# A change to a kernel

A Trainium2 kernel in raw Bass. Each change is traced through the code before it is run; then its result is given, and at the end why.

## The inputs

From the reference program:

~~~python
kernel_name = 'mk_gps_d1_gnn_r8_0f00c7'
~~~

The reference program's inputs, by name, type and shape:

~~~text
x: float32 [1250, 512]
src: int32 [20000]
dst: int32 [20000]
L0_gnn_W: float32 [512, 512]
L0_gnn_b: float32 [512]
L0_mix_Wq: float32 [512, 512]
L0_mix_bq: float32 [512]
L0_mix_Wk: float32 [512, 512]
L0_mix_bk: float32 [512]
L0_mix_Wv: float32 [512, 512]
L0_mix_bv: float32 [512]
L0_mix_Wo: float32 [512, 512]
L0_mix_bo: float32 [512]
L0_ffn_Wq: float32 [512, 512]
L0_ffn_Wgate: float32 [512, 4]
L0_ffn_Wk: float32 [512, 512]
L0_ffn_Wv: float32 [512, 512]
L0_ffn_Wb: float32 [512, 8]
L0_ffn_Wa: float32 [512, 8]
L0_ffn_A_log: float32 [8]
L0_ffn_dt_bias: float32 [8]
L0_ffn_Wg: float32 [512, 512]
L0_ffn_o_norm_weight: float32 [64]
L0_ffn_Wo: float32 [512, 512]
~~~

## The kernel

This version passes the check below. Parts that the changes do not touch are left out, as marked.

~~~python
# ... lines 1 to 3 stand in the diff
import numpy as np
N, D, H, DH = 1250, 512, 8, 64
P = 125
NT = N // P
KC = D // 128
NE = 20000
EPP = NE // P
E = 4
SLOTS = 2 * N
CL = 64
SCH = 2 * CL
NSC = -(-SLOTS // SCH)
PSLOTS = NSC * SCH
NCK = 2 * NSC
HB = H // 2
HW2 = HB * DH
QKV = 3 * HW2
WB = 4
SC = 9
NB = 2 * NT
SW = NB * SC
PLACES = SC * 128
UC = 16
LB = NT // 2
GROUPS = ((0, 5), (5, 10), (0, 4), (4, 8), (8, 10))
XR = 112
GAMMA_AT = 7
EARLY = 5
LATE = 7
LAST_ROWS = ((8, 0), (8, 1), (9, 0), (9, 1), (8, 2), (9, 2))
FEATURE_ORDER = [(t, w) for t in range(2, NT - 2) for w in range(3)] + list(LAST_ROWS)
DECAY_AT = (9, 0)
ROOTS_BEHIND = {(2, 2): 0, (3, 0): 1, (3, 2): 2, **{(t, 0): t - 1 for t in range(4, NT)}, (8, 2): 9}
DUMP = 3 * 2 * NT
MAXR = -(-NE // PLACES)
ROUND_STEPS = 10
RB = EPP // UC
FILLS = 8
OW = 126
HN = N // 2
LEVELS = 5
FLIP = 3
SEGS = [(0, 4), (4, 4), (8, 2)]
SB = 4
SR = 3
NEXT_ROWS = {2: (5, 6), 3: (7, 8), 4: (9,)}
SORT_FROM = 5
SORT_KV = 16
UNITS = KC * len(SEGS)
G_FLOOR = -110.0
BIAS_STEPS = 10
def consts():
    i = np.arange(P)
    lt = (i[:, None] < i[None, :]).astype(np.float32)
    r = np.arange(128) % CL
    row, col = r[:, None], np.arange(CL)[None, :]
    eye = (row == col).astype(np.float32)
    parts = [eye]
    for lv in range(LEVELS):
        s = 1 << lv
        off = (row // (2 * s) == col // (2 * s)) & (row // s % 2 == 1) & (col // s % 2 == 0)
        if lv >= FLIP:
# ... lines 66 to 79 left out
def gps_layer(nc, d, out):
# ... lines 81 to 85 left out
    with ctx:
# ... lines 87 to 98 left out
        with nc.sbuf_tensor("cnt_r", [128, NT * N], f32r) as cnt_r:
# ... lines 100 to 135 left out
        tB = sb("tB", [128, 2, D])
# ... lines 137 to 195 left out
        c_pos = sb("c_pos", [P, 2, NT])
        c_w = sb("c_w", [P, 2, NT])
        c_m = sb("c_m", [P, 2, NT])
        c_f = sb("c_f", [P, 2, NT])
        c_t = sb("c_t", [P, 2, NT])
        sp_t = sb("sp_t", [P, 4, NT])
        posi = sb("posi", [128, 2, NT], i32)
        gb = sb("gb", [128, NT, 2, 2 * H])
        nrm = sb("nrm", [128, 4, 2 * H])
        bet = sb("bet", [128, NCK, HB])
        bdec = sb("bdec", [128, NCK, HB])
        gtot = sb("gtot", [128, NCK, HB])
        stepT = sb("stepT", [128, 3, CL])
        headT = sb("headT", [128, 3, CL])
        gamT = sb("gamT", [128, 3, CL])
        pairs16 = sb("pairs16", [128, CL], f16)
        zpad = zeros16[0:PSLOTS - SLOTS, :].bitcast(f32)
        state = sb("state", [128, 2, HB, DH])
        sdec = big[:, 18 * D:18 * D + HW2].rearrange("p (j e) -> p j e", e=DH)
        xTu = xT[:, :, :].rearrange("p k n -> p (k n)")
        Wu = W[:, 0:4, :, :].rearrange("p w k n -> p (w k n)")
        def unit(buf, n):
            return buf[:, n * D:(n + 1) * D].rearrange("p (a n) -> p a n", n=CL)
        def half_unit(buf, n):
            return buf[:, n * D // 2:(n + 1) * D // 2].bitcast(f16).rearrange("p (a n) -> p a n", n=CL)
        tAu, tBu, tCu = (t[:, :, :].rearrange("p a n -> p (a n)") for t in (tA, tB, tC))
        ot = [big[:, s * D:(s + 1) * D].rearrange("p (c n) -> p c n", c=2) for s in range(2)]
        xnu = xn[:, :, :].rearrange("p a n -> p (a n)")
        arow = [unit(rows_all, s) for s in range(2)]
        grow = [unit(rows_all, 2 + s) for s in range(2)]
        EBS = [unit(rows_all, 4 + s) for s in range(2)]
        EB = [unit(xnu, s) for s in range(2)]
        qkn = [big[:, (10 + 2 * s) * D:(12 + 2 * s) * D] for s in range(2)]
        kp = [unit(big, 14 + s) for s in range(2)]
        vp = [unit(big, 16 + s) for s in range(2)]
        kqF = [buf[:, n * D:(n + 2) * D].rearrange("p (a w n) -> p a w n", w=2, n=CL) for buf, n in ((big, 22), (xTu, 0))]
        kF, qF = ([f[:, :, w, :] for f in kqF] for w in range(2))
        kG = [[unit(xTu, 2 + 2 * p + s) for s in range(2)] for p in range(2)]
        AT = [unit(big, 21), xTu[:, 3 * (N + 3) + 1:3 * (N + 3) + 1 + D].rearrange("p (a n) -> p a n", n=CL)]
        kD = [[unit(Wu, 2 * p + s) for s in range(2)] for p in range(2)]
        qG = [[unit(Wu, 4 + 2 * p + s) for s in range(2)] for p in range(2)]
        PT = [[unit(Wu, 8 + 2 * p + s) for s in range(2)] for p in range(2)]
        TF = [[unit(big, 8 + 11 * p + s) for s in range(2)] for p in range(2)]
        lateT = [gbp[:, :, :].rearrange("p c n -> p (c n)"), iota[:, :].bitcast(f32)] + [xT[:, k, LATE * P:N] for k in (2, 3)]
        T0, TT, RES = (unit(big, 2 + n) for n in range(3))
        RES16, FIX16 = (half_unit(big, 4 + n) for n in range(2))
        AT16 = [half_unit(tAu, s) for s in range(2)]
        B16 = [[half_unit(tAu, 2 + s) for s in range(2)], [half_unit(big, 14 + s) for s in range(2)]]
        TM = [tBu[:, s * D:(s + 1) * D].bitcast(f16).rearrange("p (a w n) -> p a w n", w=2, n=CL) for s in range(2)]
        TT16, MT16 = ([m[:, :, w, :] for m in TM] for w in range(2))
        yv = [tCu[:, c * HW2:(c + 1) * HW2].rearrange("p (j e) -> p j e", e=DH) for c in range(2)]
        zt = [tCu[:, D + c * HW2:D + (c + 1) * HW2].rearrange("p (j e) -> p j e", e=DH) for c in range(2)]
        MB, TB, TTB, DA, DB = (0, 1), (2, 4), (3, 5), 6, 7
        bank = ctx.enter_context(nc.psum_tensor("bank", [128, 8, 512], f32))
        S = {n: sem(n) for n in (
            "consts_loaded", "ident_loaded", "edges_loaded", "bias_loaded", "small_loaded",
            "eps_added", "rstd_done", "xn_done", "xT_psum", "xT_done", "iota_loaded",
            "k_psum", "relu_step", "k_exp", "k_done", "v_psum", "v_done", "kv_psum", "kv_done", "bq_ready",
            "q_psum", "q_exp", "q_done", "den_psum", "den_done", "den_stored", "share_loaded", "q_scaled", "ks_ready", "fold_psum", "fold_done",
            "h_psum", "h_done", "mix_psum", "mix_done", "filled", "onehots_done", "cells_done", "sort_oh", "sort_used", "sorted", "rounds_done", "off_psum", "round_step", "scalars", "onehots_used", "count_done", "counted", "loops_added", "deg_psum", "deg_rows_loaded", "pool_added", "deg_final", "dinv_done", "hs_done", "agg_psum", "agg_sum", "agg_done",
            "logit_psum", "gate_step", "gate_exp", "pos_psum", "pos_ready",
            "f_psum", "f_act", "ss_done", "rn_done", "rows_done",
# ... lines 258 to 264 stand in the diff
            "weighed", "mixed", "squared", "f_ms", "rooted", "f_gated", "fT_psum",
            "fT_done", "y_psum", "y_done", "ln_table", "gb_scattered", "first_scattered", "rest_scattered", "vec_order")}
        W_loaded = [sem(f"W{i}_loaded") for i in range(5)]
        gathered = [sem(f"gathered{b}") for b in range(4)]
        out_stored = [sem(f"out_stored{b}") for b in range(2)]
        arow_loaded, grow_loaded, qk_loaded, kp_loaded, vp_loaded, o_stored = (
            [sem(f"{n}{s}") for s in range(2)] for n in ("arow_loaded", "grow_loaded", "qk_loaded", "kp_loaded", "vp_loaded", "o_stored"))
        x_loaded = [sem(f"x_loaded{g}") for g in range(2)]
        block = ctx.enter_context(nc.Block())
        class Step:
            def __init__(self, eng, s, base=0):
                self.eng, self.s, self.n, self.base = eng, s, 0, base
            def __call__(self, ins):
                self.n += 1
                ins.then_inc(self.s, 1)
                self.eng.wait_ge(self.s, self.base + self.n)
        def tt3(ap):
            return ap.rearrange("p (h e) -> p h e", e=DH)
        def bc(ap, n):
            return ap.unsqueeze(2).broadcast_to([ap.shape[0], ap.shape[1], n])
        def bm(ap, n):
            return ap.unsqueeze(1).broadcast_to([ap.shape[0], n, ap.shape[1]])
        def level_count(u, lv):
            return (LEVELS - 1) * u + lv
        def m_count(u, lv):
            return (FLIP - 1) * u + lv
        def b_count(u, lv):
            return (2 * LEVELS - FLIP - 1) * u + lv + max(lv - FLIP + 1, 0)
        def feature_count(t, w):
            if w == 3:
                return 3 * NT + t + 1 if t else 7
            return 3 * (NT - 2) + 2 + LAST_ROWS.index((t, w)) if t >= NT - 2 else 3 * t + w + (1 if t < 2 else 2)
        def feature_bank(t, w):
            return (5, 2, 3, 4)[t % 4] if w == 3 else 2 + w
        def head_bank(t):
            return (DA, DB)[t - EARLY]
        def settled(eng):
            eng.wait_ge(S["filled"], FILLS)
        def got(t, c):
            return big[:, (2 + 2 * t + c) * D:(3 + 2 * t + c) * D]
        def row_tile(t):
            return big[:, t % 8 * 3 * D:(t % 8 + 1) * 3 * D]
        def sort_after_q(u):
            return SORT_KV * (NT - SORT_FROM) + SB * min(2 * u, 8 + u)
        def aggregated(t):
            return rows_all[0:P, (t - 4) * D:(t - 3) * D] if t >= 4 else (tB, tC)[t // 2][0:P, t % 2, :]
        def last_sum(dve, V, t):
            dve.wait_ge(S["y_psum"], t + 1)
            if t >= 2:
                dve.wait_ge(out_stored[t % 2], 32 * (t // 2))
            V.tensor_tensor(tC[0:P, t % 2, :], bank[0:P, 6 + t % 2, :], x_all[:, t, :], ALU.add).then_inc(S["y_done"], 1)
        @block.sync
        def _(sp):
            for n, name in enumerate(("src", "dst")):
                sp.dma_start(ei[:, n, :], d[name].rearrange("(p j) -> p j", p=P)).then_inc(S["edges_loaded"], 16)
            def load_x(t):
                for p0, p1 in ((0, XR), (XR, P)):
                    sp.dma_start(x_all[p0:p1, t, :], d["x"][t * P + p0:t * P + p1, :]).then_inc(x_loaded[t // LB], 16)
            for t in range(LB):
                load_x(t)
            sp.dma_start(ident[:, :], d["ident"]).then_inc(S["ident_loaded"], 16)
            sp.dma_start(LT[:, :], d["tri"]).then_inc(S["ident_loaded"], 16)
# ... lines 327 to 353 left out
            for s in range(NT):
                sp.wait_ge(S["count_done"], 2 * s + 2)
                sp.dma_start(deg_rows[s:s + 1, :], cnt_r[P:OW, s * N:(s + 1) * N].bitcast(f32)).then_inc(S["deg_rows_loaded"], 16)
            sp.wait_ge(S["mix_psum"], NT)
            sp.wait_ge(S["deg_psum"], 1)
            for n, name in enumerate(("L0_ffn_Wq", "L0_ffn_Wk", "L0_ffn_Wv", "L0_ffn_Wg", "L0_ffn_Wo")):
                sp.dma_start(W[:, n], d[name].rearrange("(k p) n -> p k n", p=128)).then_inc(W_loaded[n], 16)
            sp.wait_ge(S["filled"], FILLS)
            pads = qkv_slots[SLOTS:PSLOTS, :]
            for b in range(6):
                sp.dma_start(pads[:, b * HW2:(b + 1) * HW2], zpad[:, :]).then_inc(S["slot_rows_written"], 16)
            sp.dma_start(gb_slots[SLOTS:PSLOTS, :], zpad[:, 0:2 * H]).then_inc(S["slot_rows_written"], 16)
            for b in range(2):
                sp.dma_start(o_slots[PSLOTS:PSLOTS + DUMP, b * HW2:(b + 1) * HW2], zpad[:, :]).then_inc(S["slot_rows_written"], 16)
            sp.wait_ge(S["slot_rows_written"], 16 * 9)
            sp.wait_ge(S["gb_scattered"], 16 * 2 * NT)
            for b in range(2):
                q = slice(CL * b, CL * b + CL)
                sp.dma_start(gbp[q, :, :], gb_slots[0:PSLOTS, :].rearrange("(c p) n -> p c n", p=CL)).then_inc(S["gb_loaded"], 16)
            sp.wait_ge(S["rows_made"], 2)
            for rws, tile in ((step_rows, stepT), (gam_rows, gamT)):
                sp.dma_start(rws[0:256, :].rearrange("(g p) n -> p g n", p=128), tile[:, 0:2, :]).then_inc(S["slot_rows_written"], 16)
                sp.dma_start(rws[256:NCK * H, :], tile[0:64, 2, :]).then_inc(S["slot_rows_written"], 16)
            sp.wait_ge(S["slot_rows_written"], 16 * 9 + 64)
            def load_rows(dst, rws, u, loaded):
                per = rws.rearrange("(u c b j) n -> u b c (j n)", c=2, b=2, j=HB)
                for b in range(2):
                    sp.dma_start(dst[CL * b:CL * b + CL, :, :].rearrange("p (c j) n -> p c (j n)", c=2),
                                 per[u, b].partition_broadcast(CL)).then_inc(loaded, 16)
            def load_kp(u, c):
                per = qkv_slots[0:PSLOTS, D:2 * D].rearrange("(u c p) (j b n) -> u b p c j n", c=2, p=CL, b=2, n=DH)
                if u < NSC:
                    for b in range(2):
                        sp.dma_start(kp[u % 2][CL * b:CL * b + CL, c * HB:(c + 1) * HB, :], per[u, b][:, c]).then_inc(kp_loaded[u % 2], 16)
            def load_vp(u):
                per = qkv_slots[0:PSLOTS, 2 * D:3 * D].rearrange("(u c p) (b n) -> u b p c n", c=2, p=CL, b=2)
                for b in range(2):
                    sp.dma_start(vp[u % 2][CL * b:CL * b + CL, :, :].rearrange("p (c j) n -> p c (j n)", c=2),
                                 per[u, b]).then_inc(vp_loaded[u % 2], 16)
            def load_qk(u, w):
                sp.dma_start(qkn[u % 2][:, w * D:(w + 1) * D], qkv_slots[u * SCH:(u + 1) * SCH, w * D:(w + 1) * D]).then_inc(qk_loaded[u % 2], 16)
            def store_o(u):
                sp.wait_ge(S["o_done"], 2 * u + 2)
                per = o_slots[0:PSLOTS, :].rearrange("(u c p) (b n) -> u b p c n", c=2, p=CL, b=2)
                for b in range(2):
                    sp.dma_start(per[u, b], ot[u % 2][CL * b:CL * b + CL, :, :]).then_inc(o_stored[u % 2], 16)
            for s in range(2):
                load_rows(arow[s], step_rows, s, arow_loaded[s])
            for s in range(2):
                load_rows(grow[s], gam_rows, s, grow_loaded[s])
            sp.wait_ge(S["first_scattered"], 64)
            sp.wait_ge(S["rest_scattered"], 32 * (NT - 2))
            for s in range(2):
                for w in (1, 0):
                    load_qk(s, w)
            for c in range(2):
                load_kp(0, c)
            for h in range(NSC + 3):
                if h + 2 < NSC:
                    sp.wait_ge(S["eb_done"], h + 1)
                    sp.wait_ge(S["kk_psum"], h + 1)
# ... lines 415 to 421 stand in the diff
                if h + 2 < NSC:
                    sp.wait_ge(S["m_psum"], m_count(h, 1))
                    load_qk(h + 2, 0)
                if 1 <= h < NSC - 1:
                    sp.wait_ge(S["kd_done"], h)
                if 2 <= h < NSC - 1:
                    sp.wait_ge(S["s_psum"], 2 * h - 3)
                load_kp(h + 1, 0)
                if 1 <= h < NSC - 1:
                    sp.wait_ge(S["uu_psum"], h)
                load_kp(h + 1, 1)
                if h < NSC:
                    if h >= 2:
                        sp.wait_ge(S["y_ready"], 2 * h - 2)
                    load_vp(h)
                if h + 2 < NSC:
                    sp.wait_ge(S["qg_done"], h + 1)
                    load_rows(grow[h % 2], gam_rows, h + 2, grow_loaded[h % 2])
            for t in range(NT):
                sp.wait_ge(S["y_done"], t + 1)
                for p0, p1 in ((0, XR), (XR, P)):
                    sp.dma_start(out[t * P + p0:t * P + p1, :], tC[p0:p1, t % 2, :]).then_inc(out_stored[t % 2], 16)
            for b in range(2):
                sp.wait_ge(out_stored[b], 32 * NT // 2)
            for s in range(2):
                sp.wait_ge(o_stored[s], 16 * NSC)
        @block.tensor
        def _(pe):
            mm = nc.tensor.matmul
            pe.wait_ge(S["ident_loaded"], 80)
            pe.wait_ge(S["filled"], FILLS)
            def transpose_row(n, t):
                i = n * NT + t
                pe.wait_ge(S["xn_done"], i + 1)
                if i >= 2:
                    pe.wait_ge(S["xT_done"], i - 1)
                for k in range(KC):
                    last = nc.tensor.transpose(bank[:, 6 + t % 2, k * P:(k + 1) * P],
                                               (xn[0:P, t % 2, :] if n else hs[:, t, :])[:, k * 128:(k + 1) * 128], ident[0:P, 0:P])
                last.then_inc(S["xT_psum"], 1)
            def project(dst, t, w, between=None, bias=None):
                for k in range(KC):
                    last = mm(dst, xT[:, k, t * P:(t + 1) * P], W[:, w, k, :], start=(k == 0), stop=(k == KC - 1 and bias is None))
                    if between is not None:
                        between(k)
                if bias is not None:
                    pe.wait_ge(S["filled"], FILLS + 1 + BIAS_STEPS)
                    last = mm(dst, third16[:, 0:P], bias, start=False, stop=True)
                return last
            def sort_step(i):
                pe.wait_ge(S["sort_oh"], i + 1)
                mm(bank[:, 7, 0:2 * SW], oh_row[:, i // SB % SR, i % SB, :], oh_col[:, i % (SR * SB), :, :].rearrange("p a n -> p (a n)"), start=False, stop=True,
                   skip_group_check=True).then_inc(S["sort_used"], 1)
            def count_step(g, j):
                i, b0 = g * SC + j, g % 3 * 2
                if j == 0:
                    if g == 2:
                        pe.wait_ge(S["mix_done"], 7)
                    if g >= 3:
                        pe.wait_ge(S["count_done"], g - 2)
                pe.wait_ge(S["onehots_done"], i + 1)
# ... lines 483 to 700 left out
            project_rows(1, 2)
            pe.wait_ge(W_loaded[3], 32)
            pe.wait_ge(S["gate_exp"], 1)
            project_rows(0, 3)
            pe.wait_ge(S["gate_step"], 1)
            mm(bank[0:P, 1, 0:E * NT], LT[:, :], sel[:, :, :].rearrange("p e t -> p (e t)"), start=True, stop=True)
            mm(bank[0:P, 1, 64:64 + E * NT], onesq[:, :], sel[:, :, :].rearrange("p e t -> p (e t)"),
               start=True, stop=True).then_inc(S["pos_psum"], 1)
            def decay_sums():
                pe.wait_ge(S["gb_ready"], 1)
                for g in range(3):
                    c0, c1 = 16 * g, min(16 * g + 16, NCK)
                    last = nc.tensor.transpose(bank[0:(c1 - c0) * H, 6, g * CL:(g + 1) * CL], gbg[0:CL, c0 * H:c1 * H], ident[0:CL, 0:CL])
                last.then_inc(S["decay_psum"], 1)
                mm(bank[:, 7, 0:NCK * H], later, gbg[:, :], start=True, stop=True)
                mm(bank[:, 0, 0:NCK * H], alike, gbg[:, :], start=True, stop=True).then_inc(S["decay_psum"], 1)
            for t, w in FEATURE_ORDER:
                project_rows(t, w)
                if (t, w) == DECAY_AT:
                    decay_sums()
            for t in range(1, EARLY):
                project_rows(t, 3)
            pe.wait_ge(S["f_act"], feature_count(EARLY - 1, 3))
            pe.wait_ge(S["decay_exp"], 1)
            def products(b0, lhsT, rhs, start=lambda a: True):
                for a in range(8):
                    for b in range(2):
                        q = slice(CL * b, CL * b + CL)
                        last = mm(bank[q, b0, a * CL:(a + 1) * CL], lhsT[q, a, :], rhs[q, a, :], start=start(a), stop=True,
                                  skip_group_check=not start(1))
                return last
            def pair_of_banks(s, a):
                return bank[:, (TB, TTB)[a // HB][s], a % HB * 128:(a % HB + 1) * 128]
            def features(u):
                s = u % 2
                pe.wait_ge(qk_loaded[u % 2], 32 * (u // 2 + 1))
                if u >= 2:
                    pe.wait_ge(S["t_done"], u - 1)
                    pe.wait_ge(S["tt_done"], u - 1)
                for w, b0 in ((1, TB[s]), (0, TTB[s])):
                    to = bank[:, b0, :].rearrange("p (c j n) -> p c j n", c=2, j=HB)
                    for j in range(HB):
                        last = nc.tensor.transpose(to[:, :, j, :], qkn[s][:, w * D + j * 128:w * D + (j + 1) * 128], ident[:, :])
                last.then_inc(S["feat_psum"], 1)
            def key_products(u):
                s = u % 2
                pe.wait_ge(S["kF_done"], u + 1)
                pe.wait_ge(S["qF_done"], u + 1)
                for a in range(8):
                    for b in range(2):
                        q = slice(CL * b, CL * b + CL)
                        last = mm(pair_of_banks(s, a)[q, :], kF[s][q, a, :], kqF[s][q, a, :, :].rearrange("p w n -> p (w n)"), start=True, stop=True)
                last.then_inc(S["kk_psum"], 1)
            def first_m(u):
                s = u % 2
                if u >= 2:
                    pe.wait_ge(S["tf_done"], u - 1)
                pe.wait_ge(S["at16_done"], u + 1)
                pe.wait_ge(S["t16_done"], u + 1)
                products(MB[s], AT16[s], B16[0][s]).then_inc(S["m_psum"], 1)
            def first_mt(u):
# ... lines 762 to 789 stand in the diff
                pe.wait_ge(S["t_done"], u + 1)
                products(MB[s], AT[s], T0).then_inc(S["res_psum"], 1)
            def first_fix(u):
                s = u % 2
                pe.wait_ge(S["tt_done"], u + 1)
                pe.wait_ge(S["res_done"], u + 1)
                products(MB[s], RES, TT, lambda a: a == 0).then_inc(S["uu_psum"], 1)
            def second_fix(u):
                s = u % 2
                pe.wait_ge(S["uu_done"], 2 * u + 2)
                products(MB[s], RES16, FIX16, lambda a: False).then_inc(S["tf_psum"], 1)
            def old_keys(c):
                u, c2 = c // 2, c % 2
                pe.wait_ge(S["kg_done"], u + 1)
                pe.wait_ge(S["state_done"], c)
                for j in range(HB):
                    for b in range(2):
                        q = slice(CL * b, CL * b + CL)
                        last = mm(bank[q, DA, j * DH:(j + 1) * DH], kG[u // 2 % 2][u % 2][q, c2 * HB + j, :], state[q, c % 2, j, :],
                                  start=True, stop=True)
                last.then_inc(S["ks_psum"], 1)
            def solve(c):
                u, c2 = c // 2, c % 2
                pe.wait_ge(S["tf_done"], u + 1)
                pe.wait_ge(S["y_ready"], c + 1)
                if c:
                    pe.wait_ge(S["z_done"], c)
                for j in range(HB):
                    for b in range(2):
                        q = slice(CL * b, CL * b + CL)
                        last = mm(bank[q, DA, HW2 + j * DH:HW2 + (j + 1) * DH], TF[u // 2 % 2][u % 2][q, c2 * HB + j, :], yv[c % 2][q, j, :],
                                  start=True, stop=True)
                last.then_inc(S["z_psum"], 1)
            def state_part(c):
                u, c2 = c // 2, c % 2
                pe.wait_ge(S["kd_done"], u + 1)
                pe.wait_ge(S["z_done"], c + 1)
                for j in range(HB):
                    for b in range(2):
                        q = slice(CL * b, CL * b + CL)
                        last = mm(bank[q, DA, j * DH:(j + 1) * DH], kD[u // 2 % 2][u % 2][q, c2 * HB + j, :], zt[c % 2][q, j, :],
                                  start=True, stop=True)
                last.then_inc(S["s_psum"], 1)
            def out_part(c):
                u, c2 = c // 2, c % 2
                pe.wait_ge(S["qg_done"], u + 1)
                if c:
                    pe.wait_ge(S["o_done"], c)
                o0 = c % 2 * HW2
                for j in range(HB):
                    for b in range(2):
                        q = slice(CL * b, CL * b + CL)
                        mm(bank[q, DB, o0 + j * DH:o0 + (j + 1) * DH], qG[u // 2 % 2][u % 2][q, c2 * HB + j, :], state[q, c % 2, j, :],
                           start=True, stop=False)
                    for b in range(2):
                        q = slice(CL * b, CL * b + CL)
                        last = mm(bank[q, DB, o0 + j * DH:o0 + (j + 1) * DH], PT[u // 2 % 2][u % 2][q, c2 * HB + j, :], zt[c % 2][q, j, :],
                                  start=False, stop=True)
                last.then_inc(S["o_psum"], 1)
            def unit_of(stage, u, *lv):
                if 0 <= u < NSC:
                    stage(u, *lv)
# ... lines 852 to 919 left out
        def _(act):
            A = nc.scalar.activation
            def copy_tiles(t0, t1, base):
                for t in range(t0, t1):
                    act.wait_ge(S["xT_psum"], base + t + 1)
                    A(xT[:, :, t * P:(t + 1) * P], bank[:, 6 + t % 2, 0:KC * P].rearrange("p (k n) -> p k n", k=KC),
                      ACT.Copy).then_inc(S["xT_done"], 1)
            copy_tiles(0, LB, 0)
            for t in range(NT):
# ... lines 929 to 937 left out
                A(xn[0:P, t % 2, :], bank[0:P, 2 + t % 2, :], ACT.Copy).then_inc(S["v_done"], 1)
# ... lines 939 to 954 left out
            for c in range(KC):
                act.wait_ge(S["fold_psum"], c + 1)
                A(W[:, 3, c, :], bank[:, 2 + c % 2, :], ACT.Copy).then_inc(S["fold_done"], 1)
            for u in range(3, UNITS):
                q_exp(u)
            for g in range(NB):
                s, p = g // 2, g % 2
                if p:
                    act.wait_ge(S["h_psum"], s + 1)
                    A(hs[:, s, :], bank[0:P, 6, :], ACT.Copy).then_inc(S["h_done"], 1)
                act.wait_ge(S["onehots_used"], (g + 1) * SC)
                to = cnt_r[0:OW, s * N:(s + 1) * N].rearrange("p (n a) -> p n a", a=2)
                for k, (t0, n) in enumerate(HCOLS):
                    last = A(to[:, t0:t0 + n, p], bank[0:OW, g % 3 * 2 + k, 0:n], ACT.Copy)
# ... lines 969 to 986 left out
            for t in range(NT):
                A(hs_high[:, t, :], hs[:, t, :], ACT.Copy, scale=dinv[:, t:t + 1]).then_inc(S["h_done"], 1)
            copy_tiles(0, 8, NT)
            act.wait_ge(S["agg_psum"], NT)
            for w in range(2):
                feature_rows(0, w)
            copy_tiles(8, NT, NT)
            feature_rows(0, 2)
            act.wait_ge(S["gate_exp"], 1)
            A(rt[:, 0, :, 0:E], rt[:, 0, :, 0:E], ACT.Exp).then_inc(S["ln_table"], 1)
            A(rt[:, 9, 0, :], alog[:, :], ACT.Exp).then_inc(S["ln_table"], 1)
            act.wait_ge(S["gate_exp"], 2)
            A(rt[:, 1, :, :], rt[:, 1, :, :], ACT.Exp).then_inc(S["ln_table"], 1)
            A(rt[:, 2, :, :], rt[:, 2, :, :], ACT.Exp).then_inc(S["ln_table"], 1)
            act.wait_ge(S["gate_exp"], 3)
            A(rt[:, 4, :, :], rt[:, 3, :, :], ACT.Ln).then_inc(S["ln_table"], 1)
            def decays():
                act.wait_ge(S["decay_psum"], 1)
                act.wait_ge(S["step_exp"], 1)
                A(stepT[:, 0:2, :], bank[:, 6, 0:2 * CL].rearrange("p (g n) -> p g n", g=2), ACT.Exp)
                A(stepT[0:64, 2, :], bank[0:64, 6, 2 * CL:3 * CL], ACT.Exp).then_inc(S["step_exp"], 1)
                act.wait_ge(S["decay_psum"], 2)
                for b0, to in ((7, bdec), (0, gtot)):
                    for b in range(2):
                        q = slice(CL * b, CL * b + CL)
                        last = A(to[q, :, :], bank[q, b0, 0:NCK * H].rearrange("p (c b j) -> p b c j", b=2, j=HB)[:, b], ACT.Exp)
                last.then_inc(S["decay_exp"], 1)
            def row_norms(t):
                act.wait_ge(S["ss_done"], t + 1)
                A(nrm[:, t % 4, :], nrm[:, t % 4, :], ACT.Sqrt).then_inc(S["rn_done"], 1)
            act.wait_ge(S["consts_loaded"], 32)
            A(pairs16[:, :], level0T, ACT.Copy).then_inc(S["ln_table"], 1)
            for w in range(3):
                feature_rows(1, w)
            feature_rows(0, 3)
            for t, w in FEATURE_ORDER:
                feature_rows(t, w)
                if (t, w) == DECAY_AT:
                    decays()
                if (t, w) in ROOTS_BEHIND:
                    row_norms(ROOTS_BEHIND[t, w])
            for t in range(1, EARLY):
                feature_rows(t, 3)
            act.wait_ge(S["scal_done"], 1)
            for k in range(2):
                A(lateT[k][:, 0:N - LATE * P], xT[:, k, LATE * P:N], ACT.Copy)
            flat = lambda a: a.rearrange("p a n -> p (a n)")
            def key_features(u):
                s = u % 2
                act.wait_ge(S["feat_psum"], u + 1)
                if u >= 2:
                    act.wait_ge(S["kg_done"], u - 1)
                    act.wait_ge(S["qg_done"], u - 1)
                A(kF[s], bank[:, TB[s], :].rearrange("p (a n) -> p a n", n=CL), ACT.Copy).then_inc(S["kF_done"], 1)
            def query_features(u):
                s = u % 2
                A(qF[s], bank[:, TTB[s], :].rearrange("p (a n) -> p a n", n=CL), ACT.Copy).then_inc(S["qF_done"], 1)
            def keep_mt(u):
                s = u % 2
                act.wait_ge(S["tm_psum"], level_count(u, 1))
                A(MT16[s], bank[:, TB[s], :].rearrange("p (a n) -> p a n", n=CL), ACT.Copy).then_inc(S["tm_done"], 1)
            def keep_tm(u, lv):
                s = u % 2
# ... lines 1050 to 1055 stand in the diff
                else:
# ... lines 1057 to 1068 stand in the diff
            def keep_fix(u):
                s = u % 2
                act.wait_ge(S["uu_psum"], u + 1)
                A(FIX16, bank[:, MB[s], :].rearrange("p (a n) -> p a n", n=CL), ACT.Copy).then_inc(S["uu_done"], 1)
            def keep_z(c):
                act.wait_ge(S["z_psum"], c + 1)
                if c >= 2:
                    act.wait_ge(S["o_psum"], c - 1)
                A(flat(zt[c % 2]), bank[:, DA, HW2:2 * HW2], ACT.Copy).then_inc(S["z_done"], 1)
            def keep_o(c):
                u = c // 2
                act.wait_ge(S["o_psum"], c + 1)
                if u >= 2:
                    act.wait_ge(o_stored[u % 2], 32 * (u // 2))
                A(ot[u % 2][:, c % 2, :], bank[:, DB, c % 2 * HW2:(c % 2 + 1) * HW2], ACT.Copy).then_inc(S["o_done"], 1)
            def unit_of(stage, u, *lv):
                if 0 <= u < NSC:
                    stage(u, *lv)
            def chunk_of(stage, h, k):
                if h >= 2:
                    stage(2 * (h - 2) + k)
            def keep_gate(t, b0):
                act.wait_ge(S["f_psum"], feature_count(t, 3))
                A(hs[:, t, :].rearrange("p (b j e) -> p b j e", b=2, e=DH), by_halves(b0, P), ACT.Silu).then_inc(S["f_act"], 1)
            unit_of(key_features, 0)
            unit_of(query_features, 0)
            for t in range(EARLY, LATE):
                keep_gate(t, head_bank(t))
            for h in range(NSC + 2):
                unit_of(keep_tm, h - 1, 3)
                unit_of(keep_t, h - 1)
                if h >= 3:
                    keep_o(2 * (h - 3) + 1)
                chunk_of(keep_z, h, 0)
                unit_of(keep_mt, h)
                unit_of(keep_residual, h - 1)
                unit_of(key_features, h + 1)
                unit_of(keep_tm, h, 1)
                unit_of(query_features, h + 1)
                unit_of(keep_fix, h - 1)
                chunk_of(keep_z, h, 1)
                unit_of(keep_tm, h, 2)
                chunk_of(keep_o, h, 0)
            keep_o(NCK - 1)
            def weigh(t):
                act.wait_ge(gathered[t % 4], 32 * (t // 4 + 1))
                A(got(t, 0)[0:P, :], got(t, 0)[0:P, :], ACT.Copy, scale=c_t[:, 0, t:t + 1]).then_inc(S["weighed"], 1)
            def square(t):
                act.wait_ge(S["mixed"], t + 1)
                A(got(t, 1)[0:P, :], got(t, 0)[0:P, :], ACT.Square).then_inc(S["squared"], 1)
            def root(t):
                act.wait_ge(S["f_ms"], t + 1)
                A(nrm[0:P, t % 4, 0:H], nrm[0:P, t % 4, 0:H], ACT.Sqrt).then_inc(S["rooted"], 1)
            def keep_columns(t):
                act.wait_ge(S["fT_psum"], t + 1)
                if t >= 2:
                    act.wait_ge(S["y_psum"], t - 1)
                A(fT[:, t % 2, 0:KC * P], bank[:, 4 + t % 2, 0:KC * P], ACT.Copy).then_inc(S["fT_done"], 1)
            keep_gate(LATE, 0)
            keep_gate(LATE + 1, 1)
            weigh(0)
            keep_gate(LATE + 2, 2)
# ... lines 1131 to 1150 left out
        def _(pool):
            G = nc.gpsimd
            for buf, value in ((ones, 1.0), (onesq, 1.0), (one40, 1.0), (zeros16, 0.0), (phalf, -0.5),
                               (state, 0.0), (goes_on, 1.0), (xT[:, :, N:], 0.0)):
                G.memset(buf[tuple(slice(None) for _ in buf.shape)], value).then_inc(S["filled"], 1)
            pool.wait_ge(S["filled"], FILLS)
            G.memset(goes_on.rearrange("p (b j) -> p b j", b=NB)[:, :, 0:1], 0.0).then_inc(S["filled"], 1)
            def rstd_of(n):
                g = slice(*GROUPS[n - 1])
# ... lines 1160 to 1169 left out
            mid, low = slice(32, 64), slice(64, 96)
# ... lines 1171 to 1227 left out
            def add_eye(u):
                s = u % 2
                pool.wait_ge(S["t16_done"], u + 1)
                G.tensor_tensor(AT[s], AT[s], bm(eye64, 8), ALU.add).then_inc(S["ati_done"], 1)
# ... lines 1232 to 1287 left out
        def _(dve):
# ... lines 1289 to 1305 left out
            flat = lambda a: a.rearrange("p b j -> p (b j)")
# ... lines 1307 to 1357 left out
            step(V.tensor_tensor_scan(flat(seen), goes_on, flat(binm), 0.0, ALU.mult, ALU.add))
# ... lines 1359 to 1365 left out
            spare, dump = slice(96, 128), nrm[96:128, 0, 0:1]
# ... lines 1367 to 1633 left out
            def gates_in():
                dve.wait_ge(S["gb_loaded"], 32)
                for b in range(2):
                    last = V.tensor_copy(gbg[:, :].rearrange("p (c b j) -> p b c j", b=2, j=HB)[:, b],
                                         gbp[:, :, 0:H].rearrange("p c (j b) -> p b c j", b=2)[:, b])
                last.then_inc(S["gb_ready"], 1)
                for b in range(2):
                    q = slice(CL * b, CL * b + CL)
                    step(V.tensor_copy(bet[q, :, :], gbp[q, :, H:2 * H].rearrange("p c (j b) -> p b c j", b=2)[:, b]))
                step(V.memset(headT[:, :, :], 0.0))
            def decay_rows():
# ... lines 1645 to 1648 left out
                V.tensor_tensor_scan(flat(gamT), flat(stepT), flat(headT), 0.0, ALU.mult, ALU.add).then_inc(S["rows_made"], 1)
# ... lines 1650 to 1679 left out
            pd = lambda o: bank[:, DA, o * HW2:(o + 1) * HW2].rearrange("p (j e) -> p j e", e=DH)
            def decay_matrix(u):
# ... lines 1682 to 1684 left out
                if u >= 2:
                    dve.wait_ge(S["pt_done"], u - 1)
                V.tensor_tensor_scan(flat(EB[s]), flat(arow[s]), flat(EBS[s]), 0.0, ALU.mult, ALU.add).then_inc(S["eb_done"], 1)
            def pk(s, w):
                return bank[:, TB[s]:TTB[s] + 1, :].rearrange("p z (a w n) -> p z a w n", w=2, n=CL)[:, :, :, w, :]
# ... lines 1690 to 1695 left out
            def lower16(u):
                s = u % 2
                dve.wait_ge(S["at_done"], u + 1)
                V.tensor_tensor(AT16[s], AT[s], bm(eye64, 8), ALU.add).then_inc(S["at16_done"], 1)
            def pairs(u):
                s = u % 2
                if u >= 2:
                    dve.wait_ge(S["tt_psum"], u - 1)
                dve.wait_ge(S["at16_done"], u + 1)
                step(V.tensor_tensor(TT16[s], AT16[s], bm(pairs16[:, :], 8), ALU.mult))
                V.transpose(B16[0][s], TT16[s]).then_inc(S["t16_done"], 1)
            def scores(u):
                s = u % 2
                dve.wait_ge(S["kk_psum"], u + 1)
                V.tensor_tensor(by_bank(PT[u // 2 % 2][s]), pk(s, 1), by_bank(EB[s]), ALU.mult).then_inc(S["pt_done"], 1)
            def level_b(u, lv):
                s = u % 2
                if lv < FLIP:
                    dve.wait_ge(S["m_psum"], m_count(u, lv))
                    V.tensor_tensor(B16[lv % 2][s], pm(MB[s]), bm(level[lv], 8), ALU.mult).then_inc(S["b_done"], 1)
                else:
                    dve.wait_ge(S["tm_psum"], level_count(u, lv))
                    flipped = B16[(lv + 1) % 2][s]
                    V.tensor_tensor(by_bank(flipped), pk(s, 1), level[lv].unsqueeze(1).unsqueeze(1).broadcast_to([128, 2, HB, CL]),
                                    ALU.mult).then_inc(S["b_done"], 1)
                    dve.wait_ge(S["b_done"], b_count(u, lv) - 1)
                    V.transpose(B16[lv % 2][s], flipped).then_inc(S["b_done"], 1)
            def residual(u):
                s = u % 2
                dve.wait_ge(S["res_psum"], u + 1)
                V.tensor_tensor(RES, bm(eye64, 8), pm(MB[s]), ALU.subtract).then_inc(S["res_done"], 1)
            def second_fix(u):
                s = u % 2
                dve.wait_ge(S["tf_psum"], u + 1)
                V.tensor_tensor(TF[u // 2 % 2][s], pm(MB[s]), TT, ALU.add).then_inc(S["tf_done"], 1)
            def right_side(c):
# ... lines 1732 to 1734 left out
                V.tensor_tensor(yv[c % 2], vp[u % 2][:, c % 2 * HB:(c % 2 + 1) * HB, :], pd(0), ALU.subtract).then_inc(S["y_ready"], 1)
# ... lines 1736 to 1807 left out
def kernel(**inputs):
    import concourse.bacc as bacc
    from concourse.bass_utils import run_bass_kernel_spmd
# ... lines 1811 to 1815 left out
    a["L0_ffn_Wo"] = a["L0_ffn_Wo"].reshape(HB, 2, DH, D).transpose(1, 0, 2, 3).reshape(D, D)
# ... lines 1817 to 1827 left out
~~~

## The check

Each version is built for the chip and then run in the instruction-level simulator with its race detector on. The run must end, and the outputs must be finite and agree with the reference within bounds. A version can fail by a data race, a semaphore race, a deadlock, NaN or inf, wrong values, a read of memory that it has not written, or a refusal by the build. The simulator fills memory that was never written with NaN and refuses most reads of bytes that still belong to an earlier tile. The race detector takes semaphore waits and drains, with what follows from them, as order. Queue order serves between TensorE's matmuls and transposes, except in the row-tile case below; on another engine it does not order a compute instruction's write after an earlier compute instruction's read, whatever the distance. It also counts as data races, when nothing orders them, two engines on one PSUM bank and 32-partition quadrant, reads included; two matmuls from different row tiles of one tiling mode into one bank and quadrant; and two Pool instructions in which different Q7 cores both read or both write the same 16 partitions, the cores being counted from each operand's start partition. A wait on an engine's compute instruction covers its earlier compute instructions. Most reads of SBUF or PSUM bytes last written under another tensor's name are refused, padding included.

## Change 1, to the kernel above

~~~diff
--- before.py
+++ after.py
@@ -1,3 +1,4 @@
+import itertools
 import concourse.bass as bass
 from concourse import mybir
 from contextlib import ExitStack
@@ -258,7 +259,7 @@
             "gb_loaded", "gb_ready", "step_exp", "rows_made", "decay_psum", "decay_exp", "scal_done",
             "slot_rows_written",
             "feat_psum", "kF_done", "qF_done", "src_built", "eb_done", "ebs_done", "kk_psum", "at_done",
-            "at16_done", "ati_done", "pt_done", "t16_done", "m_psum", "b_done", "tm_psum", "tm_done", "t_psum", "tt_psum",
+            "at16_done", "ati_done", "pt_done", "t16_done", "m_psum", "b_done", "tm_psum", "tm_done", "mh_psum", "tt_psum",
             "t_done", "tt_done", "res_psum", "res_done", "uu_psum", "uu_done", "tf_psum", "tf_done",
             "kg_done", "qg_done", "kd_done", "ks_psum", "y_ready", "z_psum", "z_done", "s_psum", "sdec_done",
             "state_done", "o_psum", "o_done",
@@ -415,7 +416,7 @@
                     load_rows(arow[h % 2], step_rows, h + 2, arow_loaded[h % 2])
                     sp.wait_ge(S["feat_psum"], h + 1)
                     if h >= 1:
-                        sp.wait_ge(S["t_psum"], h)
+                        sp.wait_ge(S["tt_psum"], h)
                     load_qk(h + 2, 1)
                 if h >= 3:
                     store_o(h - 3)
@@ -762,28 +763,39 @@
                 s = u % 2
                 pe.wait_ge(S["pt_done"], u + 1)
                 products(TB[s], B16[0][s], AT16[s]).then_inc(S["tm_psum"], 1)
+            def other_half(b, c2):
+                to = (b + c2) % 2
+                return slice(CL * to, CL * to + CL)
             def level_up(u, lv):
                 s = u % 2
                 B = B16[lv % 2][s]
                 pe.wait_ge(S["b_done"], b_count(u, lv))
                 pe.wait_ge(S["tm_done"], level_count(u, lv))
+                def masks_of(c2):
+                    for i, b in itertools.product(range(HB), range(2)):
+                        a, q = c2 * HB + i, slice(CL * b, CL * b + CL)
+                        last = mm(bank[other_half(b, c2), MB[s], a * CL:(a + 1) * CL], MT16[s][q, a, :], B[q, a, :], start=True, stop=True)
+                    return last
                 if lv < FLIP - 1:
-                    products(MB[s], MT16[s], B).then_inc(S["m_psum"], 1)
-                for i in range(HB):
-                    for c2 in range(2):
-                        for b in range(2):
-                            a, to = c2 * HB + i, (b + c2) % 2 if lv >= 2 else b
-                            q = slice(CL * b, CL * b + CL)
-                            last = mm(pair_of_banks(s, a)[CL * to:CL * to + CL, :], B[q, a, :], TM[s][q, a, :, :].rearrange("p w n -> p (w n)"),
-                                      start=True, stop=True)
+                    masks_of(0).then_inc(S["mh_psum"], 1)
+                for i, c2, b in itertools.product(range(HB), range(2), range(2)):
+                    a, q = c2 * HB + i, slice(CL * b, CL * b + CL)
+                    last = mm(pair_of_banks(s, a)[other_half(b, c2), :], B[q, a, :], TM[s][q, a, :, :].rearrange("p w n -> p (w n)"),
+                              start=True, stop=True)
                 last.then_inc(S["tm_psum"], 1)
+                if lv < FLIP - 1:
+                    pe.wait_ge(S["mh_psum"], u + 1)
+                    masks_of(1).then_inc(S["m_psum"], 1)
             def last_level(u):
                 s, lv = u % 2, LEVELS - 1
                 B = B16[lv % 2][s]
                 pe.wait_ge(S["b_done"], b_count(u, lv))
                 pe.wait_ge(S["tm_done"], level_count(u, lv))
-                products(TB[s], TT16[s], B).then_inc(S["t_psum"], 1)
-                products(TTB[s], B, TT16[s]).then_inc(S["tt_psum"], 1)
+                for n, lhsT, rhs in ((0, TT16[s], B), (HW2, B, TT16[s])):
+                    for i, c2, b in itertools.product(range(HB), range(2), range(2)):
+                        a, q = c2 * HB + i, slice(CL * b, CL * b + CL)
+                        last = mm(bank[other_half(b, c2), (TB, TTB)[c2][s], n + i * CL:n + (i + 1) * CL], lhsT[q, a, :], rhs[q, a, :], start=True, stop=True)
+                last.then_inc(S["tt_psum"], 1)
             def residual(u):
                 s = u % 2
                 pe.wait_ge(S["ati_done"], u + 1)
@@ -1050,6 +1062,8 @@
                 act.wait_ge(S["tm_psum"], level_count(u, lv + 1))
                 if lv >= FLIP - 1:
                     act.wait_ge(S["b_done"], b_count(u, lv + 1) - 1)
+                else:
+                    act.wait_ge(S["m_psum"], m_count(u, lv + 1))
                 if lv == LEVELS - 2:
                     A(TT16[s].rearrange("p (z a) n -> p z a n", z=2),
                       bank[:, TB[s]:TTB[s] + 1, :].rearrange("p z (a w n) -> p z a w n", w=2, n=CL)[:, :, :, 0, :], ACT.Copy).then_inc(S["tm_done"], 1)
@@ -1057,12 +1071,12 @@
                     A(TM[s].rearrange("p (z a) w n -> p z (a w n)", z=2), bank[:, TB[s]:TTB[s] + 1, :], ACT.Copy).then_inc(S["tm_done"], 1)
             def keep_t(u):
                 s = u % 2
-                act.wait_ge(S["t_psum"], u + 1)
+                both = lambda a: a.rearrange("p (z a) n -> p z (a n)", z=2)
+                act.wait_ge(S["tt_psum"], u + 1)
                 if u:
                     act.wait_ge(S["tf_done"], u)
-                A(flat(T0), bank[:, TB[s], :], ACT.Copy).then_inc(S["t_done"], 1)
-                act.wait_ge(S["tt_psum"], u + 1)
-                A(flat(TT), bank[:, TTB[s], :], ACT.Copy).then_inc(S["tt_done"], 1)
+                A(both(T0), bank[:, TB[s]:TTB[s] + 1, 0:HW2], ACT.Copy).then_inc(S["t_done"], 1)
+                A(both(TT), bank[:, TB[s]:TTB[s] + 1, HW2:2 * HW2], ACT.Copy).then_inc(S["tt_done"], 1)
             def keep_residual(u):
                 act.wait_ge(S["res_done"], u + 1)
                 A(RES16, RES, ACT.Copy).then_inc(S["uu_done"], 1)
~~~

### Trace

1. Hunks in diff order.
 - `import itertools` is added.
 - The name `t_psum` is replaced by `mh_psum`.
 - Sync: the wait before `load_qk(h + 2, 1)` becomes `tt_psum >= h`.
 - TensorE `level_up`: the mask product into MB is split into `masks_of(0)` and `masks_of(1)`, with `mh_psum` between. `other_half` now applies at every level.
 - `last_level`: T and TT both land in TB and TTB, columns 0:256 and 256:512. Only `tt_psum` is incremented.
 - ScalarE `keep_tm`: a level below FLIP-1 gains a wait on `m_psum`.
 - `keep_t`: one wait on `tt_psum`, then two copies that each read two banks.

2. Names. `itertools` is imported at the top of the file. `other_half` stands before `level_up` in the same TensorE function. `masks_of` closes over `s` and `B`, with its own `last`. The printed users of `t_psum` (sync, `last_level`, `keep_t`) are all changed. Left-out lines are unchanged text and cannot be searched here.

3. Values: which half does c2=1 occupy at each level? Before, the halves crossed at lv 2 and 3. Now they cross at lv 1, 2, 3 and 4.
 - lv 1: MT16, TT16 and B16[1] are straight, since `keep_mt`, `pairs` and `level_b(u,1)` read straight data. Outputs in MB (masks) and TTB (pair) for a=4..7 are swapped.
 - lv 2: `level_b(u,2)` reads MB, so B is swapped for a=4..7. `keep_tm(u,1)` stores TM swapped for the same a. Both operands sit on the same partitions, and the output swaps back to straight.
 - lv 3: straight in, swapped out.
 - lv 4: `keep_tm(u,3)` gives TT16 swapped and `level_b(u,4)` gives B swapped. The output of `last_level` is straight.
 Four crossings are even, so T0 and TT are straight, as `residual` needs beside AT.

4. Do the masks survive the swap? `r = np.arange(128) % CL` makes both 64-partition halves identical in the constants. The `V.transpose` at lv 3 and 4 works in 32×32 blocks, and masks with 2s = 16 or 32 stay inside such blocks, so the half does not matter.

5. Row tiles in MB[s]. `masks_of(0)` sends row tile b to half b. `masks_of(1)` sends row tile b to half 1-b, so half 0 sees row tile 0 and then row tile 1. The Trainium skill's PSUM page says different row tiles may not be in one bank and quadrant together. Between them stands `pe.wait_ge(S["mh_psum"], u + 1)`. `mh_psum` rises once a unit, only at lv 1, because lv < FLIP-1 = 2 and lv 0 belongs to `first_m`. Values are u=0: 1, u=5: 6, u=19: 20. The increment sits on the last matmul of `masks_of(0)`, so its wait covers all eight.

6. Neighbours in MB. `first_m(u)` put row tile 0 in half 0. `masks_of(1)` comes after the wait on `b_done` at 6u+1, and `level_b(u,1)` waited for `m_psum` 2u+1. Later, `residual` writes half b from row b. That is behind `level_up(u,2)`'s `tm_done` 4u+2, whose copy waited for `m_psum` 2u+2. Ordered.

7. Row tiles in TB and TTB. `pair_of_banks` gives c2=0 to TB and c2=1 to TTB. TB half b is written by row tile b only, and TTB half 1-b by row tile b only. The new lv 1 crossing meets `key_products`, which wrote TTB straight. `first_mt` waits for `pt_done` u+1, and `scores` waited for `kk_psum` u+1, so completion lies between. Level 2 and level 3 keep the same tile-to-half mapping.

8. `last_level` banks. It overwrites TB and TTB after `tm_done` 4u+4 (`keep_tm(u,3)` has read w=0) and `b_done` 6u+6 (`level_b(u,4)` has read w=1). Columns: n=0 and n=256, i*64 up to 192, last end 512. Each output stays in one bank. Mapping: TB straight, TTB crossed, the same row tiles as level 3 left there. `features(u+2)` waits for both `t_done` and `tt_done` at u+1, so the two-bank reads of `keep_t` are over before transposes return. `key_products(u+2)` then writes TTB straight, also behind those waits.

9. `keep_t` shapes. `both(T0)` is [128, 2, 256] and the source `bank[:, 2:4, 0:256]` (or 4:6) is [128, 2, 256]. Element a = 4*z+i comes from bank z, column i*64, which matches a = c2*HB+i. Columns 256:512 are B^T·TT16, the old TTB product, so TT keeps its meaning. ScalarE reading PSUM into SBUF is legal.

10. T0 against RES16 and FIX16: these share big[2D:3D]. `keep_t` still waits for `tf_done` u before either copy. `second_fix` finished its products before `tf_done`. Closed for u=1 and up, while at u=0 nothing has used them.

11. Is TM overwritten early? `masks_of(1)` reads MT16 after `tm_psum` has already risen to 4u+2, so `keep_tm(u,1)` could overwrite MT16 under it. The new else branch waits for `m_psum` at m_count(u,2)=2u+2: 2 at u=0, 12 at u=5. `first_m` gives 2u+1 and `masks_of(1)` gives 2u+2, so the wait is met exactly by `masks_of(1)`. For lv 2 and 3, the other branch and `tm_psum` remain.

12. B16. `masks_of(1)` reads B16[1]. `level_b(u,2)` writes B16[0] after 2u+2, and `level_b(u,3)` writes B16[1] later still. `pairs(u)` writes TT16 and B16[0] after `tt_psum` u-1, now raised by the last product of `last_level`, which covers both loops.

13. Can the waits deadlock? The wait before `masks_of(1)` needs only TensorE's own earlier matmul. `keep_tm(u,1)` needs `masks_of(1)`, which no later ScalarE step delays. Sync waits for `tt_psum` h rather than the former first product, and no wait on TensorE separates the two products. The order of stages in TensorE's main loop is left out, but no stage call moves in it. All `m_psum` increments come from TensorE in program order, so no different increment can meet a wait.

14. Accumulation. Every changed matmul has start and stop true on its own columns. Clearing written bits does not erase data, and none of these groups adds to another.

15. Weighing. The riskiest access is `masks_of(1)` writing MB across halves and reading MT16 late. It is closed by the `mh_psum` wait for the bank and the `m_psum` wait in `keep_tm` for the buffer. The parity of crossings keeps the values right. The left-out TensorE stage order and views such as `pm` remain a small risk. The forecast is a pass.

Verdict before the run: it passes the check (chance of passing: 88 in 100).

### Result

The version passed the check. It also gave the right result on a Trainium2 chip.

## Why change 1 passed

A near version failed with a data race:

~~~text
RaceCondition: Single-core race (core 0)
WRITE(tB) without proper synchronization with prior op READ(tB) which is PE instruction #1382, but this WRITE is only synchronized with PE instructions through #1381.
Prior Instruction I-3162 :  PE Matmult wait:S[mh_psum]>=1 out=[dt.float32@bank_set+262400:[[4096, 64], [1, 64]]] in=[dt.float16@big_set+7424:[[25000, 64], [1, 64]], dt.float16@tB_set+576:[[2048, 64], [1, 64]]] start_tensor_calc=True stop_tensor_calc=True tile_size=(64, 64) tile_position=(0, 64) 
[cut]
~~~

From that version to this one:

~~~diff
--- before.py
+++ after.py
@@ -1063,4 +1063,6 @@
                 if lv >= FLIP - 1:
                     act.wait_ge(S["b_done"], b_count(u, lv + 1) - 1)
+                else:
+                    act.wait_ge(S["m_psum"], m_count(u, lv + 1))
                 if lv == LEVELS - 2:
                     A(TT16[s].rearrange("p (z a) n -> p z a n", z=2),
~~~

The easiest place to break is the late half of the masks. `level_up` raises `tm_psum` after the pair products, and only then does `masks_of(1)` read `MT16[s]`, which lies in `tB`. `keep_tm(u, 1)` overwrites all of `TM[s]`, `MT16[s]` included. Its `tm_psum` wait covers only earlier TensorE work. The new `act.wait_ge(S["m_psum"], m_count(u, lv + 1))` waits for 2u+2, which `masks_of(1)` raises on its last matmul.

The near version lacks exactly that `else`. The message names the read as the matmul with `wait:S[mh_psum]>=1`. Its output 262400 is 64·4096+256, so partition 64, a=4. Its `tB_set+576` is 4·128+64, the w=1 half of `TM[0]`. That is the first matmul of `masks_of(1)` at u=0. The write is synchronized only through #1381, likely the last pair matmul. The writer is likely `keep_tm(0, 1)`, as its instruction is cut from the message.

The rule comes from the check and the message: a write after another engine's read needs a wait that covers that read. In the kernel before the change, the whole mask product preceded the pair products, so the `tm_psum` wait covered its reads.

Inside TensorE, `pe.wait_ge(S["mh_psum"], u + 1)` separates the row tiles that meet in one half of MB, as the Trainium skill's PSUM page requires.

The trace in hindsight. The forecast was right. Step 11 decided it: it asked whether `keep_tm(u,1)` could overwrite MT16 after `tm_psum` 4u+2, and closed it with `m_psum` 2u+2 (2 at u=0, 12 at u=5). The near version's race confirms that danger. The passing run settles, for the checker, the doubts about the TensorE stage order and views such as `pm`. Step 13 leaned on the left-out main loop, and step 5's one `mh_psum` increment per unit assumes it calls `level_up` once below level 2.

To carry over. When part of a matmul group is moved behind the increment that frees its operands, check every writer of those operands for a wait on a later increment that covers the moved matmuls.
